# A change to a kernel

A Trainium2 kernel in raw Bass. Each change is traced through the code before it is run; then its result is given, and at the end why.

## The inputs

From the reference program:

~~~python
kernel_name = 'mk_early_fusion_d2_tok_img768_r4_1d703c'
~~~

The reference program's inputs, by name, type and shape:

~~~text
x: float32 [32, 3, 128, 128]
txt: float32 [32, 32, 192]
L0_tok_weight: float32 [192, 3, 16, 16]
L0_tok_move_bias: float32 [3]
L0_attn_Wq: float32 [192, 192]
L0_attn_bq: float32 [192]
L0_attn_Wk: float32 [192, 192]
L0_attn_bk: float32 [192]
L0_attn_Wv: float32 [192, 192]
L0_attn_bv: float32 [192]
L0_attn_Wo: float32 [192, 192]
L0_attn_bo: float32 [192]
L0_ffn_slots: float32 [64, 192]
L0_ffn_scale: float32 [64]
L0_ffn_fc1_weight: float32 [64, 192, 768]
L0_ffn_fc1_bias: float32 [64, 768]
L0_ffn_fc2_weight: float32 [64, 768, 192]
L0_ffn_fc2_bias: float32 [64, 192]
L0_ffn_norm_weight: float32 [192]
L1_attn_Wq: float32 [192, 192]
L1_attn_Wk: float32 [192, 192]
L1_attn_Wv: float32 [192, 192]
L1_ffn_Wr: float32 [192, 8]
L1_ffn_W1: float32 [8, 192, 768]
L1_ffn_b1: float32 [8, 768]
L1_ffn_W2: float32 [8, 768, 192]
L1_ffn_b2: float32 [8, 192]
~~~

## The kernel

This version passes the check below. Parts that the changes do not touch are left out, as marked.

~~~python
from contextlib import ExitStack
import itertools
import math
import numpy as np
import concourse.bass as bass
from concourse import mybir
F32 = mybir.dt.float32
BF16 = mybir.dt.bfloat16
F32R = mybir.dt.float32r
ALU = mybir.AluOpType
ACT = mybir.ActivationFunctionType
AX = mybir.AxisListType
B = 32
T_IMG, T_TXT = 64, 32
T = T_IMG + T_TXT
D = 192
HALF = D // 2
PATCH, CIN = 16, 3
KP = CIN * PATCH * PATCH
KC = KP // 128
NH, DH = 12, 16
HH = NH // 2
HPAD = 32
# ... lines 24 to 26 left out
def slot_rows():
    rows = np.arange(NS)
# ... lines 29 to 33 left out
NS = 64
F = 768
FC = F // 128
GS = 8
NGR = NS // GS
SC = 4
SH = NS // 2
KQ = D // 64
UNIT = 2 * KQ * F
NU = 7
PER = 4
NE = 8
NW1, NW2K = NE * F, NE * D
NW2 = FC * NW2K
# ... lines 48 to 58 stand in the diff
    eng.wait_ge(sem, b * per + per)
def reused(eng, sem, b, depth, per=1):
    if not isinstance(b, int) or b >= depth:
        eng.wait_ge(sem, b * per - (depth - 1) * per)
def steps(eng, n, stages, unroll=UNROLL, depth=UNROLL):
    last = max(lag for _, lag in stages)
    first = -(-(last + depth) // unroll) * unroll
    for t in range(first):
        for stage, lag in stages:
# ... lines 68 to 75 left out
        for stage, lag in stages:
# ... lines 77 to 80 left out
        for stage, lag in stages:
# ... lines 82 to 95 left out
def build(nc, A):
    with ExitStack() as ctx:
        g = Prog(nc)
        def sem(name):
            return ctx.enter_context(nc.semaphore(name))
        def sb(name, shape, dt=F32):
            return ctx.enter_context(nc.sbuf_tensor(name, shape, dt))
# ... lines 103 to 109 stand in the diff
        g.nmr = sb("nmr", [T, B])
        g.lnt = sb("lnt", [T, 4, B])
        g.late = sb("late", [128, 6 * D + 4 * D + T + 2 * NE])
        g.a1 = dict(zip(("wqkv", "cos", "sin", "nsin", "mask", "wr"),
                        carve(g.late, ([HALF, 2, 3 * D], [T, 2 * D], [T, D], [T, D], [T, T], [HALF, 2, NE]))))
        g.s_a1, g.s_means = sem("s_a1"), sem("s_means")
        NF = NU - 2
        assert NW + NW2K == NF * UNIT and 4 * NW2K == B * D
        held = ExitStack()
        g.flat = held.enter_context(nc.sbuf_tensor("flat", [128, NF * UNIT + B * D], F32))
        g.ring = [g.flat[:, u * UNIT:(u + 1) * UNIT] for u in range(NF)]
        g.h = g.flat[0:T, NF * UNIT:].rearrange("p (b d) -> p b d", d=D)
# ... lines 122 to 127 stand in the diff
        with ExitStack() as lists:
            def small(name, shape):
                return lists.enter_context(nc.sbuf_tensor(name, shape, F32))
            with ExitStack() as layer0:
                def small0(name, shape):
                    return layer0.enter_context(nc.sbuf_tensor(name, shape, F32))
# ... lines 134 to 137 left out
                with ExitStack() as weights:
                    def weight(name, shape):
                        return weights.enter_context(nc.sbuf_tensor("a_" + name, shape, F32))
# ... lines 141 to 150 left out
                soft_moe(nc, A, g)
            g.clear_sems()
            held.close()
            expert_weights(nc, g, held)
            g.lg = small("t_lg", [T, B, NE])
            g.colsum = small("t_colsum", [T, NE])
            g.iota, g.padrow = small("iota", [128, 128]), small("padrow", [128, 2])
            g.before, g.tokid = small("before", [T, T]), small("tokid", [T, B])
            g.s_rw = g.phase_sem("s_rw")
            attention1(nc, A, g)
            route(nc, A, g)
        expert_tiles(nc, A, g)
        held.close()
def carve(whole, shapes):
    at = 0
    for rows, *rest in shapes:
        size = math.prod(rest)
        part = whole[0:rows, at:at + size]
        yield part if len(rest) == 1 else part.rearrange("p (a b) -> p a b", a=rest[0]) if len(rest) == 2 else (
            part.rearrange("p (a b c) -> p a b c", a=rest[0], b=rest[1]))
        at += size
def layernorm_scale(eng_v, eng_s, g, s):
    st = g.stats
    mean, half_diff, var, sq = (g.lnt[:, i, :] for i in range(4))
    if eng_v is not None:
        v = eng_v
        v.tensor_tensor(mean, st[:, :, 1], st[:, :, 4], ALU.add).then_inc(s, 1)
        v.tensor_tensor(half_diff, st[:, :, 1], st[:, :, 4], ALU.subtract).then_inc(s, 1)
# ... lines 179 to 192 left out
def expert_weights(nc, g, held):
    def halves(name, shape):
        return held.enter_context(nc.sbuf_tensor("w_" + name, shape, F32R))
    names = ("a", "b", *range(FC))
    size = {n: NW1 if n in ("a", "b") else NW2K for n in names}
# ... lines 198 to 214 stand in the diff
        if gr + 1 < NGR:
            pairs.append((gr + 1, 0))
        pairs.append((gr, 2))
    return [(gr, part + i) for gr, part in pairs for i in range(2)]
ORDER = use_order()
TURN = {unit: u for u, unit in enumerate(ORDER)}
def load_unit(sp, A, g, u):
    gr, part = ORDER[u]
# ... lines 223 to 231 left out
def load_attention0(sp, A, g):
    w = g.a0
    sp.dma_start(w["sl"][:, :], A["slots"]).then_inc(g.s_slw, 16)
    sp.dma_start(w["sl_scale"][:, :], A["slot_scale"].unsqueeze(1)).then_inc(g.s_slw, 16)
    sp.dma_start(g.nw[:, :], A["norm_w"].unsqueeze(0).broadcast_to([T, D])).then_inc(g.s_slw, 16)
# ... lines 237 to 243 left out
def attention0(nc, A, g):
    CH = 4
    NQ = B // CH
    NU_ROWS = 12
    LAG = 5
    LAST = B + LAG + 5
    NTOKI = B * T_IMG
    CHT = 512
    NCH = NTOKI // CHT
    TPC = CHT // 128
    SPC = CHT // T_IMG
    with ExitStack() as ctx:
        def sem(name):
            return g.phase_sem("a_" + name)
        def sb(name, shape, dt=F32):
            return ctx.enter_context(nc.sbuf_tensor("a_" + name, shape, dt))
# ... lines 260 to 264 left out
        last = g.ring[NU - 2]
# ... lines 266 to 294 left out
        s_x = [sem(f"x{c}") for c in range(NCH)]
# ... lines 296 to 300 left out
        s_xn, s_bo, s_xTp, s_xTs, s_qp, s_kp, s_vp, s_qs, s_ks, s_vs = (
            sem(n) for n in ("xn", "bo", "xTp", "xTs", "qp", "kp", "vp", "qs", "ks", "vs"))
        s_sc, s_mx, s_sub, s_exp, s_sum = (sem(n) for n in ("sc", "mx", "sub", "exp", "sum"))
# ... lines 304 to 332 left out
        def wide(small, n):
            return small.unsqueeze(2).broadcast_to([small.shape[0], small.shape[1], n])
# ... lines 335 to 394 left out
            def add_bias(b):
                pool.wait_ge(s_xn, b + 1)
                pool.tensor_tensor(g.h[:, b, :], g.h[:, b, :], bo[:, :], ALU.add).then_inc(s_bo, 1)
# ... lines 398 to 490 left out
                def stage(b):
                    act.wait_ge(s_pTp, b * NG + r + 1)
                    if b >= 1:
                        act.wait_ge(s_oTp, b)
                    act.activation(pT[:, r, :, :], bank_pT(b, r).rearrange("p (h t) -> p h t", t=T), ACT.Copy).then_inc(s_pTs, 1)
# ... lines 496 to 768 left out
            def turn(r):
                def stage(b):
                    if r == 0:
                        pe.wait_ge(s_exp, b + 1)
                    if b == B - 1:
                        pe.wait_ge(s_pTs, b * NG)
                    elif b or r:
                        pe.wait_ge(s_pTs, b * NG + r)
                    for j in range(HG):
                        mm = pe.transpose(bank_pT(b, r)[:, j * T:(j + 1) * T], p[:, b % 2, r * HG + j, :], g.ident[0:T, 0:T])
                    mm.then_inc(s_pTp, 1)
                return stage
# ... lines 781 to 895 left out
        def sb(name, shape, dt=F32):
            return ctx.enter_context(nc.sbuf_tensor("m_" + name, shape, dt))
# ... lines 898 to 900 left out
def slot_ffn(nc, A, g):
    with ExitStack() as ctx:
        def sem(name):
            return g.phase_sem("f_" + name)
        def sb(name, shape, dt=F32):
            return ctx.enter_context(nc.sbuf_tensor("f_" + name, shape, dt))
        NCK = 2 * FC
        N2 = F // 2
        hid = sb("hid", [128, 2, F])
# ... lines 910 to 916 left out
        s_b1, s_b2, s_h1, s_hid_a, s_hid_v, s_hTp, s_hb, s_gelu, s_y2p, s_y2s = (
            sem(n) for n in ("b1", "b2", "h1", "hid_a", "hid_v", "hTp", "hb", "gelu", "y2p", "y2s"))
        b_h = [[g.ps[:, 2 * n + r, 0:N2] for r in range(2)] for n in range(2)]
        b_hT = [g.ps[:, 4 + q, :] for q in range(3)]
        b_y = g.ps[:, 7, 0:2 * D].rearrange("p (m d) -> p m d", m=4)
# ... lines 922 to 974 left out
            def add_bias(gr):
                for q in range(3):
                    v.wait_ge(s_hTp, 3 * gr + q + 1)
                    if gr >= 1:
                        v.wait_ge(s_y2p, 2 * gr)
                    v.tensor_tensor(hT[:, 4 * q:4 * q + 4, :].rearrange("p k (c b) -> p k c b", c=SC),
                                    b_hT[q].rearrange("p (k c b) -> p k c b", k=4, c=SC),
                                    b1[:, gr, 4 * q:4 * q + 4, :].unsqueeze(3).broadcast_to([128, 4, SC, B]),
                                    ALU.add).then_inc(s_hb, 1)
# ... lines 984 to 999 left out
        def _(pe):
# ... lines 1001 to 1004 left out
            def first(gr):
                w1 = [landed(gr, i).rearrange("p (c k f) -> p c k f", c=2, k=KQ) for i in range(2)]
                if gr >= 1:
                    pe.wait_ge(s_hid_a, 2 * gr)
                    pe.wait_ge(s_hid_v, 2 * gr)
                for n in range(2):
                    for k in range(KQ):
                        for c in range(SC):
                            for r in range(2):
                                rows = slice(64 * r, 64 * r + 64)
                                mm = pe.matmul(b_h[n][r][B * c:B * (c + 1), :], g.yT[rows, k, SC * gr + c, :],
                                               w1[c // 2][rows, c % 2, k, n * N2:(n + 1) * N2],
                                               start=(k == 0), stop=(k == KQ - 1), tile_position=(64 * r, B * c))
                    mm.then_inc(s_h1, 1)
            def turn(gr):
                pe.wait_ge(s_hid_a, 2 * gr + 2)
                pe.wait_ge(s_hid_v, 2 * gr + 2)
                for q in range(3):
                    if gr >= 1:
                        pe.wait_ge(s_hb, 3 * (gr - 1) + q + 1)
                    for m in range(4):
                        r, k = (4 * q + m) // FC, (4 * q + m) % FC
                        mm = pe.transpose(b_hT[q][:, 128 * m:128 * (m + 1)], hid[:, r, 128 * k:128 * (k + 1)], g.ident[:, :])
                    mm.then_inc(s_hTp, 1)
            def second(gr):
                for r in range(2):
                    w2 = landed(gr, 2 + r).rearrange("p (c k d) -> p c k d", c=SC, k=FC)
                    pe.wait_ge(s_gelu, 3 * gr + 2 + r)
                    if gr >= 1:
                        pe.wait_ge(s_y2s, gr)
                    for j in range(2):
                        for k in range(FC):
                            for quad in range(4):
                                c, half = 2 * j + quad % 2, quad // 2
                                mm = pe.matmul(b_y[32 * quad:32 * quad + 32, 2 * r + j, :],
                                               hT[:, FC * r + k, B * c:B * (c + 1)],
                                               w2[:, c, k, half * HALF:(half + 1) * HALF], start=(k == 0),
                                               stop=(k == FC - 1), tile_position=(0, 32 * quad))
                    mm.then_inc(s_y2p, 1)
# ... lines 1044 to 1051 left out
            for part, bank in enumerate(b_mean):
                at = 2 * D * part
# ... lines 1054 to 1056 left out
def attention1(nc, A, g):
    with ExitStack() as ctx:
        def sem(name):
            return g.phase_sem("b_" + name)
        def sb(name, shape, dt=F32):
            return ctx.enter_context(nc.sbuf_tensor("b_" + name, shape, dt))
# ... lines 1063 to 1074 left out
        s_keep, s_hTp, s_hTs, s_gp, s_gs, s_ones = (
            sem(n) for n in ("keep", "hTp", "hTs", "gp", "gs", "ones"))
        (s_xTp, s_xTs, s_qk, s_v, s_vs, s_ra, s_rot, s_rTp, s_rTs, s_sc, s_msk, s_mx, s_nm, s_exp, s_rs,
         s_pTp, s_pTs, s_o, s_res, s_st, s_ln) = (sem(n) for n in (
             "xTp", "xTs", "qk", "v", "vs", "ra", "rot", "rTp", "rTs", "sc", "msk", "mx", "nm", "exp", "rs",
             "pTp", "pTs", "o", "res", "st", "ln"))
        b_x = g.ps[0:HALF, 0, 0:2 * T].rearrange("p (k t) -> p k t", k=2)
# ... lines 1082 to 1087 left out
        b_hT = g.ps[0:HALF, 7, 0:2 * T].rearrange("p (k t) -> p k t", k=2)
# ... lines 1089 to 1093 left out
        PART = 8
        s_cmm, s_cres, s_cst, s_lnv, s_lnl, s_lnr, s_csp, s_css, s_wc = (
            sem(n) for n in ("cmm", "cres", "cst", "lnv", "lnl", "lnr", "csp", "css", "wc"))
        block = ctx.enter_context(nc.Block())
        @block.sync
        def _(sp):
            sp.wait_ge(s_cmm, B)
            sp.dma_start(g.iota[:, :], A["iota"]).then_inc(g.s_rw, 16)
            sp.dma_start(g.padrow[:, :], A["padrow"]).then_inc(g.s_rw, 16)
# ... lines 1103 to 1108 stand in the diff
                v.wait_ge(s_cmm, b + 1)
                two = g.h[:, b, :].rearrange("p (two d) -> p two d", two=2)
                v.tensor_tensor(two, g.ps[0:T, 2 * (b % NB):2 * (b % NB) + 2, 0:HALF], two, ALU.add).then_inc(s_cres, 1)
# ... lines 1112 to 1114 left out
            def variance(c):
                part = slice(c * PART, (c + 1) * PART)
# ... lines 1117 to 1119 left out
                v.tensor_tensor(half_diff, st[:, :, 1], st[:, :, 4], ALU.subtract).then_inc(s_lnv, 1)
# ... lines 1121 to 1126 left out
            def rotate(b, i):
# ... lines 1128 to 1132 left out
                scale = g.rstd[:, bass.ds(b, 1)]
# ... lines 1134 to 1174 left out
        def _(pool):
# ... lines 1176 to 1187 left out
            def split_low(b, i):
                n = b - SPLIT_AT
                if 0 <= n < len(g.pieces):
                    _, full, hi, lo = g.pieces[n]
# ... lines 1192 to 1251 left out
        def _(pe):
            for b in range(B):
                if b >= NB:
                    pe.wait_ge(s_cres, b - NB + 1)
                for half in range(2):
                    rows = slice(NS * half, NS * half + NS)
# ... lines 1258 to 1298 left out
            def turn_h(b, i):
# ... lines 1300 to 1304 left out
                mm.then_inc(s_hTp, 1)
# ... lines 1306 to 1320 left out
def route(nc, A, g):
    with ExitStack() as ctx:
        def sem(name):
            return g.phase_sem("r1_" + name)
        def sb(name, shape, dt=F32):
            return ctx.enter_context(nc.sbuf_tensor("r1_" + name, shape, dt))
        iota, padrow, before, tokid = g.iota, g.padrow, g.before, g.tokid
        ones = sb("ones", [T, 256])
        m = sb("m", [T, 2, B])
# ... lines 1330 to 1336 stand in the diff
        place = sb("place", [T, 2, B])
        tile = sb("tile", [T, 2, B])
        row = sb("row", [T, 2, B])
        NP = 8
        PART = NPAIR // NP
        b1s = sb("b1s", [128, NE * F // 128])
        b1_hi = sb("b1_hi", [128, NE * F // 128], F32R)
        b1_lo = sb("b1_lo", [128, NE * F // 128], F32R)
        s_b1, s_b1h, s_b1l = sem("b1"), sem("b1h"), sem("b1l")
        ohp = sb("ohp", [T, 2, PART, 128], F32R)
# ... lines 1347 to 1353 stand in the diff
        MAGIC = 1.5 * 2 ** 23
        b_intra = g.ps[0:T, 0, 0:256].rearrange("p (e b) -> p e b", e=NE)
        b_cnt = g.ps[0:T, 1, 0:256].rearrange("p (e b) -> p e b", e=NE)
        b_list = g.ps[:, 2, 0:4 * NTILES].rearrange("p (c n) -> p c n", c=4)
        block = ctx.enter_context(nc.Block())
        @block.sync
        def _(sp):
            sp.dma_start(A["out"][0:NTOK, :].rearrange("(b t) d -> t b d", t=T), g.h[:, :, :]).then_inc(s_h, 16)
            sp.dma_start(b1s[:, :], A["moe_b1"].rearrange("e (q f) -> (e q) f", f=NE * F // 128)).then_inc(s_b1, 16)
            sp.wait_ge(s_zero, 1)
            sp.dma_start(A["out"][NTOK:NTOK + 128, :], zero[:, 0:D]).then_inc(s_tab, 16)
            sp.dma_start(A["xtab"][NTOK:NTOK + 128, :], zero[:, :]).then_inc(s_tab, 16)
            rows = A["xtab"][0:NTOK, :].rearrange("(b t) d -> t b d", t=T)
            for q in range(4):
                sp.wait_ge(s_norm, (q + 1) * B // 4)
                part = slice(q * B // 4, (q + 1) * B // 4)
                sp.dma_start(rows[:, part, 0:D], g.h[:, part, :]).then_inc(s_tab, 16)
                sp.dma_start(rows[:, part, D:DX], g.h[:, part, 2 * 64:D]).then_inc(s_tab, 16)
            sp.wait_ge(s_tab, 10 * 16)
            sp.wait_ge(g.s_b1r, 32)
        @block.gpsimd
        def _(pool):
            pool.memset(ones[:, :], 1.0).then_inc(s_ones, 1)
            pool.memset(zero[:, :], 0.0).then_inc(s_zero, 1)
# ... lines 1378 to 1387 stand in the diff
                pool.wait_ge(s_occ, q + 1)
                occ = info[:, q % 2, :, 0, :].bitcast(F32)
                cols = slice(PART * (q % half), PART * (q % half) + PART)
                pool.tensor_tensor(info[:, q % 2, :, 1, :], occ, tokid[:, cols].unsqueeze(2).broadcast_to([T, PART, NTILES]),
                                   ALU.mult).then_inc(s_info, 1)
                pool.tensor_tensor(info[:, q % 2, :, 3, :], occ, c_lo[:, q // half, cols].bitcast(F32).unsqueeze(
                    2).broadcast_to([T, PART, NTILES]), ALU.mult).then_inc(s_info, 1)
        @block.scalar
        def _(act):
# ... lines 1397 to 1399 left out
            act.activation(b1_hi[:, :], b1s[:, :], ACT.Copy).then_inc(s_b1h, 1)
            act.wait_ge(s_h, 16)
            with act.Fori(0, B // UNROLL) as j:
                for i in range(UNROLL):
                    hb = g.h[:, bass.ds(j * UNROLL + i, 1), :]
                    act.activation(hb, hb, ACT.Identity, scale=g.rstd[:, bass.ds(j * UNROLL + i, 1)],
                                   bias=g.nmr[:, bass.ds(j * UNROLL + i, 1)]).then_inc(s_norm, 1)
            act.wait_ge(s_tab, 10 * 16)
            for _, full, hi, _ in g.late_pieces:
                act.activation(hi, full, ACT.Copy).then_inc(g.s_hi, 1)
        @block.vector
        def _(v):
            done = [0]
            def link(ins):
                done[0] += 1
                ins.then_inc(s_v, 1)
                v.wait_ge(s_v, done[0])
            def wide(x, n):
                return x.unsqueeze(2).broadcast_to([x.shape[0], x.shape[1], n])
# ... lines 1419 to 1434 left out
            v.tensor_tensor(ex[:, :], m[:, 1, :], m[:, 0, :], ALU.subtract).then_inc(s_d, 1)
# ... lines 1436 to 1444 left out
            upto_, n_, tiles, ctiles, shift = (e8[:, i, :] for i in range(5))
            start = e8[:, 5, :]
            link(v.tensor_copy(upto_, cum[:, :, B - 1]))
# ... lines 1448 to 1459 stand in the diff
            for k in range(2):
                link(v.tensor_tensor(key[:, :, :], pos[:, :, :].rearrange("p e b -> p b e"), oh[:, k, :, :], ALU.mult))
                link(v.tensor_reduce(place[:, k, :], key[:, :, :], AX.X, ALU.add))
# ... lines 1463 to 1469 left out
            v.tensor_tensor(c_lo[:, :, :], c[:, :, :], c_hi[:, :, :].bitcast(F32), ALU.subtract).then_inc(s_clo, 1)
            for q in range(NP):
                cols = slice(PART * q, PART * q + PART)
                if q >= 2:
                    v.wait_ge(s_part, q - 1)
                v.tensor_tensor(info[:, q % 2, :, 0, :], iota[0:T, 0:NTILES].unsqueeze(1).broadcast_to([T, PART, NTILES]),
                                wide(flat(tile)[:, cols], NTILES), ALU.is_equal).then_inc(s_occ, 1)
                v.tensor_tensor(ohp[:, q % 2, :, :], iota[0:T, :].unsqueeze(1).broadcast_to([T, PART, 128]),
                                wide(flat(row)[:, cols], 128), ALU.is_equal).then_inc(s_ohp, 1)
# ... lines 1479 to 1486 stand in the diff
            link(v.tensor_copy(lst[:, 0, :], b_list[:, 0, :]))
            link(v.scalar_tensor_tensor(lst[:, 1, :], lst[:, 0, :], padrow[:, 1:2], b_list[:, 1, :], ALU.mult, ALU.add))
            link(v.tensor_scalar(g.idx[:, :], lst[:, 1, :], padrow[:, 0:1], None, ALU.add))
            link(v.tensor_copy(g.cw[:, :], b_list[:, 2, :]))
            link(v.tensor_tensor(g.cw[:, :], b_list[:, 3, :], g.cw[:, :], ALU.add))
        @block.tensor
        def _(pe):
            pe.wait_ge(s_both, 1)
# ... lines 1495 to 1497 left out
            for q in range(NP):
                pe.wait_ge(s_ohp, 2 * q + 2)
                pe.wait_ge(s_info, 2 * q + 2)
                for j in range(PART):
                    mm = pe.matmul(b_list, ohp[:, q % 2, j, :], info[:, q % 2, j, :, :], start=(q == 0 and j == 0),
                                   stop=(q == NP - 1 and j == PART - 1))
                mm.then_inc(s_list if q == NP - 1 else s_part, 1)
def expert_tiles(nc, A, g):
    with ExitStack() as ctx:
        def sem(name):
# ... lines 1508 to 1548 stand in the diff
                if t == NX - 1:
                    for n in on_pool:
# ... lines 1551 to 1585 stand in the diff
                v.wait_ge(g.s_hi, n_early + n + 1)
                _, full, hi, lo = g.late_pieces[n]
                v.tensor_tensor(lo, full, hi.bitcast(F32), ALU.subtract).then_inc(s_lo_v, 1)
# ... lines 1589 to 1670 stand in the diff
    xs = np.zeros_like(x)
    xs[:, :, 1:, 1:] = x[:, :, :-1, :-1]
# ... lines 1673 to 1676 left out
    q = {
# ... lines 1678 to 1680 left out
        "tok_move": np.tile(a["L0_tok_move_bias"], KP // CIN).reshape(KC, 128).T,
# ... lines 1682 to 1689 left out
    rows = slot_rows()
# ... lines 1691 to 1703 left out
    q["causal"] = np.where(np.tril(np.ones((T, T), bool)), 0.0, -1e30).astype(np.float32)
    q["a1_wqkv"] = np.concatenate([a["L1_attn_Wq"], a["L1_attn_Wk"], a["L1_attn_Wv"]], 1)
    q.update({"moe_wr": a["L1_ffn_Wr"], "moe_b1": a["L1_ffn_b1"], "moe_b2": a["L1_ffn_b2"]})
    w1, w2 = a["L1_ffn_W1"].transpose(1, 0, 2).reshape(D, NW1), a["L1_ffn_W2"]
    q["moe_w"] = np.concatenate([w1[:128], np.concatenate([w1[128:], w1[128:]], 0),
                                 w2.reshape(NE, FC, 128, D).transpose(2, 1, 0, 3).reshape(128, NW2)], 1)
    q["iota"] = np.tile(np.arange(128, dtype=np.float32), (128, 1))
    pad = NTOK + np.arange(128, dtype=np.float32)
    q["padrow"] = np.stack([pad, -pad], 1)
    q["before"] = np.triu(np.ones((T, T), np.float32), 1)
    q["tokid"] = (np.arange(T)[:, None] + T * np.arange(B)[None, :]).astype(np.float32)
    wo = np.zeros((2, HG, 2, DH, D), np.float32)
    heads = a["L0_attn_Wo"].reshape(NH, DH, D)
    for r in range(NG):
        for s in range(HG):
            wo[r // 2, s, r % 2] = heads[head_at(r, s)]
    q["a0_wo"] = wo.reshape(2 * 128, D)
    return {k: np.ascontiguousarray(v) for k, v in q.items()}
def declare(nc, arrays):
    A = {k: nc.dram_tensor(f"in_{k}", v.shape, mybir.dt.from_np(v.dtype), kind="ExternalInput").ap()
# ... lines 1724 to 1729 stand in the diff
    from concourse.bass_utils import run_bass_kernel_spmd as run
    arrays = lay_out(inputs)
# ... lines 1732 to 1735 left out
~~~

## The check

Each version is built for the chip and then run in the instruction-level simulator with its race detector on. The run must end, and the outputs must be finite and agree with the reference within bounds. A version can fail by a data race, a semaphore race, a deadlock, NaN or inf, wrong values, a read of memory that it has not written, or a refusal by the build. The simulator fills memory that was never written with NaN and refuses most reads of bytes that still belong to an earlier tile.

## Change 1, to the kernel above

~~~diff
--- before.py
+++ after.py
@@ -48,11 +48,14 @@
 NW = 2 * NW1 + NW2
 PIECE = F
 DX = 4 * 64
-NTILES = 55
+MT = 256
+NWB = 4
+NTB = 31
+NTILES = 2 * NTB
 NTOK = B * T
 NX = 4
 NPAIR = 2 * B
-assert NTILES >= (2 * NTOK + NE * 127) // 128 and UNIT == SC * FC * D
+assert NTB >= (2 * NTOK + NE * (MT - 1)) // MT and UNIT == SC * FC * D
 EPS = 1e-5
 UNROLL = 4
 def item(eng, sem, b, per=1):
@@ -103,7 +106,7 @@
         g.ident = sb("ident", [128, 128])
         g.idx = sb("idx", [128, NTILES], mybir.dt.uint32)
         g.cw = sb("cw", [128, NTILES])
-        g.te = sb("te", [128, NTILES], mybir.dt.int32)
+        g.te = sb("te", [128, NTB], mybir.dt.int32)
         g.s_const = sem("s_const")
         g.stats = sb("stats", [T, B, 6])
         g.rstd = sb("rstd", [T, B])
@@ -122,6 +125,8 @@
         g.s_e, g.s_hi, g.s_lo, g.s_top, g.s_b1r = (sem(n) for n in ("s_e", "s_hi", "s_lo", "s_top", "s_b1r"))
         g.s_x = [sem(f"s_x{i}") for i in range(NX)]
         g.s_add = sem("s_add")
+        g.s_w1d = sem("s_w1d")
+        g.s_w1 = [sem(f"s_w1_{i}") for i in range(NWB)]
         g.s_ring = [sem(f"s_ring{i}") for i in range(NU)]
         psum = ctx.enter_context(nc.psum_tensor("psum", [128, 8, 512], F32))
         g.ps = psum
@@ -198,17 +203,17 @@
     full = {n: g.flat[:, at:at + size[n]] for n, at in zip(names, itertools.accumulate(size.values(), initial=0))}
     lo = {n: halves(f"lo_{n}", [128, size[n]])[:, :] for n in ("a", "b")}
     pairs = halves("pairs", [128, 2, FC, NW2K])
-    hi = {n: halves(f"hi_{n}", [128, size[n]])[:, :] for n in ("a", "b")}
+    last = halves("hi_ab", [128, 2 * NW1])
+    hi = {n: last[:, i * NW1:(i + 1) * NW1] for i, n in enumerate(("a", "b"))}
+    g.w1_buf = [last[:, i * 4 * F:(i + 1) * 4 * F].rearrange("p (m f) -> p m f", m=4) for i in range(NWB)]
     for k in range(FC):
         lo[k], hi[k] = pairs[:, 0, k, :], pairs[:, 1, k, :]
-    g.w_lo = {n: lo[n].rearrange("p (e f) -> p e f", e=NE) for n in ("a", "b")}
-    g.w_hi = {n: hi[n].rearrange("p (e f) -> p e f", e=NE) for n in ("a", "b")}
+    g.w1_parts = [part.rearrange("p (e f) -> p e f", e=NE) for part in (lo["a"], hi["a"], lo["b"], hi["b"])]
     g.w_pairs = pairs[:, :, :, :].rearrange("p two k (e d) -> p two k e d", e=NE)
     def pieces(some):
         return [(n == "b", *(w[n][:, c:c + PIECE] for w in (full, hi, lo))) for n in some for c in range(0, size[n], PIECE)]
     g.pieces = pieces(("b", "a", 0, FC - 1))
     g.late_pieces = pieces(range(1, FC - 1))
-    g.b1_rows = hi["b"][64:66, :]
 def use_order():
     pairs = [(0, 0)]
     for gr in range(NGR):
@@ -1103,6 +1108,16 @@
             sp.dma_start(g.before[:, :], A["before"]).then_inc(g.s_rw, 16)
             sp.dma_start(g.tokid[:, :], A["tokid"]).then_inc(g.s_rw, 16)
             sp.dma_start(g.flat[:, 0:NW], A["moe_w"]).then_inc(g.s_e, 16)
+            for first, (low, high) in ((2, (2, 3)), (0, (0, 1))):
+                done = NE if first else 2 * NE
+                sp.wait_ge(g.s_hi, done)
+                sp.wait_ge(g.s_lo, done)
+                if first:
+                    sp.wait_ge(g.s_top, NE)
+                for m in (low, high):
+                    rows = 64 if m == 3 else 128
+                    sp.dma_start(A["w1tab"][:, 0:rows, m * F:(m + 1) * F].rearrange("e p f -> p e f"),
+                                 g.w1_parts[m][0:rows, :, :].bitcast(F32)).then_inc(g.s_w1d, 16)
         @block.vector
         def _(v):
             def add_slots(b):
@@ -1330,7 +1345,7 @@
         ex = sb("ex", [T, B])
         c = sb("c", [T, 2, B])
         key, oh, both, cnt, cum, zero, tef, lst = carve(g.late, (
-            [T, B, NE], [T, 2, B, NE], [T, B, NE], [T, NE, B], [T, NE, B], [128, DX], [T, NTILES], [128, 2, NTILES]))
+            [T, B, NE], [T, 2, B, NE], [T, B, NE], [T, NE, B], [T, NE, B], [128, DX], [T, NTB], [128, 2, NTILES]))
         lg2 = cum[:, :, :].rearrange("p e b -> p (e b)").rearrange("p (b e) -> p b e", e=NE)
         pos = cum
         e8 = sb("e8", [T, 6, NE])
@@ -1347,7 +1362,7 @@
         info = sb("info", [T, 2, PART, 4, NTILES], F32R)
         c_hi = sb("c_hi", [T, 2, B], F32R)
         c_lo = sb("c_lo", [T, 2, B], F32R)
-        tge = sb("tge", [T, NTILES, NE])
+        tge = key[:, 0:NTB, :]
         s_h, s_zero, s_norm, s_tab = (sem(n) for n in ("h", "zero", "norm", "tab"))
         s_ones, s_v, s_d, s_ex, s_both, s_pre, s_occ, s_info, s_ohp, s_part, s_chi, s_clo, s_list = (
             sem(n) for n in ("ones", "v", "d", "ex", "both", "pre", "occ", "info", "ohp", "part", "chi", "clo", "list"))
@@ -1378,10 +1393,9 @@
             pool.wait_ge(s_b1h, 1)
             pool.tensor_tensor(b1_lo[:, :], b1s[:, :], b1_hi[:, :].bitcast(F32), ALU.subtract).then_inc(s_b1l, 1)
             pool.wait_ge(s_b1l, 1)
-            pool.wait_ge(g.s_lo, len(g.pieces))
-            pool.wait_ge(g.s_top, sum(p[0] for p in g.pieces))
             for i, row in enumerate((b1_hi, b1_lo)):
-                pool.dma_start(g.b1_rows[i:i + 1, :].rearrange("a (p f) -> a p f", p=128), row[:, :]).then_inc(g.s_b1r, 16)
+                pool.dma_start(A["w1tab"][:, 64 + i, 3 * F:4 * F].rearrange("e (q f) -> e q f", q=16),
+                               row[:, :].bitcast(F32)).then_inc(g.s_b1r, 16)
             pool.wait_ge(s_clo, 1)
             half = NP // 2
             for q in range(NP):
@@ -1448,12 +1462,12 @@
             link(v.memset(start, 0.0))
             link(v.tensor_copy(e8[:, 5, 1:NE], e8[:, 0, 0:NE - 1]))
             link(v.tensor_tensor(n_, upto_, start, ALU.subtract))
-            link(v.tensor_scalar(tiles, n_, 1.0 / 128, 127.0 / 128 - 0.5 + 1.0 / 256, ALU.mult, ALU.add))
+            link(v.tensor_scalar(tiles, n_, 1.0 / MT, (MT - 1.0) / MT - 0.5 + 0.5 / MT, ALU.mult, ALU.add))
             link(v.tensor_scalar(tiles, tiles, MAGIC, None, ALU.add))
             link(v.tensor_scalar(tiles, tiles, -MAGIC, None, ALU.add))
             link(v.tensor_tensor_scan(ctiles, ones[:, 0:NE], tiles, 0.0, ALU.mult, ALU.add))
             link(v.tensor_tensor(shift, ctiles, tiles, ALU.subtract))
-            link(v.scalar_tensor_tensor(shift, shift, 128.0, start, ALU.mult, ALU.subtract))
+            link(v.scalar_tensor_tensor(shift, shift, float(MT), start, ALU.mult, ALU.subtract))
             link(v.tensor_tensor(pos[:, :, :], cum[:, :, :], cnt[:, :, :], ALU.subtract))
             link(v.tensor_tensor(pos[:, :, :], b_intra, pos[:, :, :], ALU.add))
             link(v.tensor_tensor(pos[:, :, :], pos[:, :, :], wide(shift, B), ALU.add))
@@ -1479,8 +1493,8 @@
                 v.wait_ge(s_occ, q + 1)
                 v.tensor_tensor(info[:, q % 2, :, 2, :], info[:, q % 2, :, 0, :].bitcast(F32),
                                 wide(flat(c_hi)[:, cols].bitcast(F32), NTILES), ALU.mult).then_inc(s_ohp, 1)
-            link(v.tensor_tensor(tge[:, :, :], wide(iota[0:T, 0:NTILES], NE),
-                                 ctiles.unsqueeze(1).broadcast_to([T, NTILES, NE]), ALU.is_ge))
+            link(v.tensor_tensor(tge[:, :, :], wide(iota[0:T, 0:NTB], NE),
+                                 ctiles.unsqueeze(1).broadcast_to([T, NTB, NE]), ALU.is_ge))
             link(v.tensor_reduce(tef[:, :], tge[:, :, :], AX.X, ALU.add))
             link(v.tensor_scalar(g.te[0:T, :], tef[:, :], float(NE - 1), None, ALU.min))
             v.wait_ge(s_list, 1)
@@ -1508,41 +1522,49 @@
             return g.phase_sem("x_" + name)
         def sb(name, shape, dt=F32):
             return ctx.enter_context(nc.sbuf_tensor("x_" + name, shape, dt))
-        N2 = F // 2
-        xg = sb("xg", [128, NX, DX])
-        one = sb("one", [128, 128])
-        x_hi = sb("x_hi", [128, 2, 128], F32R)
-        x_lo = sb("x_lo", [128, 2, 128], F32R)
-        hid = sb("hid", [128, F])
-        h_hi = sb("h_hi", [128, FC, 128], F32R)
-        h_lo = sb("h_lo", [128, FC, 128], F32R)
+        NF1 = 3
+        NYS = 4
+        BEHIND = 10
+        xg, ys = carve(g.late, ([128, NX, DX], [128, NYS, D]))
+        one = sb("one", [128, 256])
+        x_hi = sb("x_hi", [128, 2, 2, MT], F32R)
+        x_lo = sb("x_lo", [128, 2, 2, MT], F32R)
+        h_hi = sb("h_hi", [128, FC, MT], F32R)
+        h_lo = sb("h_lo", [128, FC, MT], F32R)
         b2 = sb("b2", [128, NE, D])
-        ys = sb("ys", [128, 2, D])
-        (s_b2, s_mem, s_one, s_lo_v, s_sum, s_xTp, s_xh, s_xl, s_h1, s_r0, s_r1, s_hTp, s_hh, s_hl, s_y, s_ya, s_ys) = (
-            sem(n) for n in ("b2", "mem", "one", "lo_v", "sum", "xTp", "xh", "xl", "h1", "r0", "r1", "hTp", "hh", "hl", "y", "ya",
-                             "ys"))
+        (s_b2, s_mem, s_one, s_lo_v, s_sum, s_xTp, s_xh, s_xl, s_h1, s_hh, s_hl, s_y, s_ya, s_ys) = (
+            sem(n) for n in ("b2", "mem", "one", "lo_v", "sum", "xTp", "xh", "xl", "h1", "hh", "hl", "y", "ya", "ys"))
         s_x, s_add = g.s_x, g.s_add
-        b_x = g.ps[:, 0, 0:256].rearrange("p (k t) -> p k t", k=2)
-        b_h = [g.ps[:, 1 + n, 0:N2] for n in range(2)]
-        b_hT = [g.ps[:, 3 + n, 0:3 * 128].rearrange("p (k t) -> p k t", k=3) for n in range(2)]
-        b_y = [g.ps[:, 5 + i, 0:2 * D].rearrange("p (two d) -> p two d", two=2) for i in range(2)]
+        b_x = g.ps[:, 0, 0:2 * MT].rearrange("p (k t) -> p k t", k=2)
+        b_f = [g.ps[:, 1 + n, 0:MT] for n in range(NF1)]
+        b_y = [[g.ps[:, 4 + 2 * i + half, 0:2 * D].rearrange("p (two d) -> p two d", two=2) for half in range(2)]
+               for i in range(2)]
         n_early = len(g.pieces)
         on_pool = [n for n in range(len(g.late_pieces)) if n % 2 == 1]
         on_vector = [n for n in range(len(g.late_pieces)) if n % 2 == 0]
         block = ctx.enter_context(nc.Block())
         @block.sync
         def _(sp):
-            sp.dma_start(b2[:, :, :], A["moe_b2"].unsqueeze(0).broadcast_to([128, NE, D])).then_inc(s_b2, 16)
+            sp.wait_ge(g.s_w1d, 4 * 16)
+            sp.wait_ge(g.s_b1r, 32)
+            for i in range(NTB):
+                e = sp.value_load(g.te[0:1, i:i + 1], min_val=0, max_val=NE - 1)
+                if i >= NWB:
+                    sp.wait_ge(s_h1, (i - NWB + 1) * FC)
+                sp.dma_start(g.w1_buf[i % NWB].bitcast(F32), A["w1tab"][bass.ds(e, 1), :, :].rearrange("a p (m f) -> p (a m) f", m=4)
+                             ).then_inc(g.s_w1[i % NWB], 16)
+                if i == 0:
+                    sp.dma_start(b2[:, :, :], A["moe_b2"].unsqueeze(0).broadcast_to([128, NE, D])).then_inc(s_b2, 16)
         @block.gpsimd
         def _(pool):
             pool.memset(one[:, :], 1.0).then_inc(s_mem, 1)
             pool.wait_ge(s_mem, 1)
-            pool.tensor_copy(x_lo[64:128, 1, :], one[64:128, :]).then_inc(s_one, 1)
-            pool.wait_ge(s_one, 1)
-            for t in range(NTILES + 4):
+            for n in range(2):
+                pool.tensor_copy(x_lo[64:128, n, 1, :], one[64:128, :]).then_inc(s_one, 1)
+            for t in range(NTILES + BEHIND):
                 if t < NTILES:
                     if t >= NX:
-                        pool.wait_ge(s_xTp, t - NX + 1)
+                        pool.wait_ge(s_xTp, (t - NX) // 2 + 1)
                     pool.indirect_dma_start(out=xg[:, t % NX, :], out_offset=None, in_=A["xtab"][:, :],
                                             in_offset=bass.IndirectOffsetOnAxis(ap=g.idx[:, t:t + 1], axis=0)
                                             ).then_inc(s_x[t % NX], 16)
@@ -1551,35 +1573,36 @@
                         pool.wait_ge(g.s_hi, n_early + n + 1)
                         _, full, hi, lo = g.late_pieces[n]
                         pool.tensor_tensor(lo, full, hi.bitcast(F32), ALU.subtract).then_inc(g.s_lo, 1)
-                i = t - 4
+                i = t - BEHIND
                 if i >= 0:
                     pool.wait_ge(s_ys, i + 1)
-                    if i >= 1:
-                        pool.wait_ge(s_add, 16 * i)
+                    if i >= 2:
+                        pool.wait_ge(s_add, 32 * (i // 2))
                     pool.indirect_dma_start(out=A["out"][:, :],
                                             out_offset=bass.IndirectOffsetOnAxis(ap=g.idx[:, i:i + 1], axis=0),
-                                            in_=ys[:, i % 2, :], in_offset=None, compute_op=ALU.add).then_inc(s_add, 16)
+                                            in_=ys[:, i % NYS, :], in_offset=None, compute_op=ALU.add).then_inc(s_add, 16)
             pool.wait_ge(s_add, 16 * NTILES)
         @block.scalar
         def _(act):
             def x_copy(i, u):
                 item(act, s_xTp, i)
-                reused(act, s_h1, i, 1, 2)
-                act.activation(x_hi[:, :, :], b_x, ACT.Copy).then_inc(s_xh, 1)
-            def relu(i, u):
-                reused(act, s_hTp, i, 1, 2)
-                act.wait_ge(s_h1, i * 2 + 1)
-                act.activation(hid[:, 0:N2], b_h[0], ACT.Relu).then_inc(s_r0, 1)
-            def turn_copy(i, u):
-                reused(act, s_y, i, 1)
-                for n in range(2):
-                    act.wait_ge(s_hTp, i * 2 + n + 1)
-                    act.activation(h_hi[:, 3 * n:3 * n + 3, :], b_hT[n], ACT.Copy).then_inc(s_hh, 1)
-            def weigh(i, u):
-                item(act, s_ya, i)
-                act.activation(ys[:, u % 2, :], ys[:, u % 2, :], ACT.Copy,
-                               scale=g.cw[:, bass.ds(i, 1)]).then_inc(s_ys, 1)
-            steps(act, NTILES, [(relu, 1), (x_copy, 0), (turn_copy, 1), (weigh, 2)])
+                reused(act, s_h1, i, 2, FC)
+                act.activation(x_hi[:, u % 2, :, :], b_x, ACT.Copy).then_inc(s_xh, 1)
+            def relu(k):
+                def stage(i, u):
+                    act.wait_ge(s_h1, i * FC + k + 1)
+                    if not isinstance(i, int) or i >= 1:
+                        act.wait_ge(s_y, i * FC + (k + 1 - FC))
+                    act.activation(h_hi[:, k, :], b_f[k % NF1], ACT.Relu).then_inc(s_hh, 1)
+                return stage
+            def weigh(half):
+                def stage(i, u):
+                    act.wait_ge(s_ya, i * 2 + half + 1)
+                    out = ys[:, (2 * u + half) % NYS, :]
+                    act.activation(out, out, ACT.Copy, scale=g.cw[:, bass.ds(i * 2 + half, 1)]).then_inc(s_ys, 1)
+                return stage
+            steps(act, NTB, [(relu(0), 1), (relu(1), 1), (x_copy, 0), (weigh(0), 3), (relu(2), 1), (weigh(1), 3),
+                             (relu(3), 1), (relu(4), 1), (relu(5), 1)])
         @block.vector
         def _(v):
             for n in on_vector:
@@ -1589,82 +1612,89 @@
             v.wait_ge(s_b2, 16)
             def x_rest(i, u):
                 item(v, s_xh, i)
-                v.tensor_tensor(x_lo[:, 0, :], b_x[:, 0, :], x_hi[:, 0, :].bitcast(F32), ALU.subtract)
-                v.tensor_tensor(x_lo[0:64, 1, :], b_x[0:64, 1, :], x_hi[0:64, 1, :].bitcast(F32),
+                v.tensor_tensor(x_lo[:, u % 2, 0, :], b_x[:, 0, :], x_hi[:, u % 2, 0, :].bitcast(F32), ALU.subtract)
+                v.tensor_tensor(x_lo[0:64, u % 2, 1, :], b_x[0:64, 1, :], x_hi[0:64, u % 2, 1, :].bitcast(F32),
                                 ALU.subtract).then_inc(s_xl, 1)
-            def relu(i, u):
-                reused(v, s_hTp, i, 1, 2)
-                v.wait_ge(s_h1, i * 2 + 2)
-                v.tensor_scalar(hid[:, N2:F], b_h[1], 0.0, None, ALU.max).then_inc(s_r1, 1)
-            def turn_rest(i, u):
-                for n in range(2):
-                    v.wait_ge(s_hh, i * 2 + n + 1)
-                    v.tensor_tensor(h_lo[:, 3 * n:3 * n + 3, :], b_hT[n], h_hi[:, 3 * n:3 * n + 3, :].bitcast(F32),
-                                    ALU.subtract).then_inc(s_hl, 1)
-            def add_bias(i, u):
-                e = v.value_load(g.te[0:1, bass.ds(i, 1)], min_val=0, max_val=NE - 1)
-                item(v, s_y, i)
-                if not isinstance(i, int) or i >= 2:
-                    v.wait_ge(s_add, i * 16 - 16)
-                v.tensor_tensor(ys[:, u % 2, :].unsqueeze(1), b_y[u % 2][:, 0, :].unsqueeze(1), b2[:, bass.ds(e, 1), :],
-                                ALU.add).then_inc(s_sum, 1)
-                item(v, s_sum, i)
-                v.tensor_tensor(ys[:, u % 2, :], b_y[u % 2][:, 1, :], ys[:, u % 2, :], ALU.add).then_inc(s_ya, 1)
-            steps(v, NTILES, [(relu, 1), (x_rest, 0), (turn_rest, 1), (add_bias, 2)])
+            def relu_rest(k):
+                def stage(i, u):
+                    v.wait_ge(s_hh, i * FC + k + 1)
+                    v.scalar_tensor_tensor(h_lo[:, k, :], b_f[k % NF1], 0.0, h_hi[:, k, :].bitcast(F32),
+                                           ALU.max, ALU.subtract).then_inc(s_hl, 1)
+                return stage
+            def add_bias(half):
+                def stage(i, u):
+                    e = v.value_load(g.te[0:1, bass.ds(i, 1)], min_val=0, max_val=NE - 1)
+                    item(v, s_y, i, FC)
+                    if not isinstance(i, int) or i >= 2:
+                        v.wait_ge(s_add, i * 32 + (16 * (half + 1) - 16 * NYS))
+                    out, bank = ys[:, (2 * u + half) % NYS, :], b_y[u % 2][half]
+                    v.tensor_tensor(out.unsqueeze(1), bank[:, 0, :].unsqueeze(1), b2[:, bass.ds(e, 1), :],
+                                    ALU.add).then_inc(s_sum, 1)
+                    v.wait_ge(s_sum, i * 2 + half + 1)
+                    v.tensor_tensor(out, bank[:, 1, :], out, ALU.add).then_inc(s_ya, 1)
+                return stage
+            steps(v, NTB, [(add_bias(0), 3), (relu_rest(0), 1), (relu_rest(1), 1), (x_rest, 0), (add_bias(1), 3),
+                           (relu_rest(2), 1), (relu_rest(3), 1), (relu_rest(4), 1), (relu_rest(5), 1)])
         @block.tensor
         def _(pe):
-            pe.wait_ge(s_one, 1)
-            pe.wait_ge(g.s_lo, n_early)
-            pe.wait_ge(g.s_b1r, 32)
+            pe.wait_ge(s_one, 2)
             regs = [pe.alloc_register(f"tile_expert{u}") for u in range(UNROLL)]
             def pick(i, u):
                 pe.reg_load(regs[u], g.te[0:1, bass.ds(i, 1)])
             def expert(u):
                 return pe.snap(regs[u], min_val=0, max_val=NE - 1)
-            def weights(w, rows, e, cols):
-                return w[0:rows, bass.ds(e, 1), cols].rearrange("p a f -> p (a f)")
             def transpose_x(i, u):
-                if isinstance(i, int):
-                    pe.wait_ge(s_x[u], 16 * (i // NX + 1))
-                else:
-                    pe.wait_ge(s_x[u], (i - u) * (16 // NX) + 16)
+                at = 2 * (u % 2)
+                for half in range(2):
+                    if isinstance(i, int):
+                        pe.wait_ge(s_x[at + half], 16 * (i // 2 + 1))
+                    else:
+                        pe.wait_ge(s_x[at + half], (i - u) * 8 + (16 * (u // 2) + 16))
                 reused(pe, s_xl, i, 1)
                 for k in range(2):
-                    mm = pe.transpose(b_x[:, k, :], xg[:, u, k * 128:(k + 1) * 128], g.ident[:, :])
+                    for half in range(2):
+                        mm = pe.transpose(b_x[:, k, 128 * half:128 * half + 128], xg[:, at + half, k * 128:(k + 1) * 128],
+                                          g.ident[:, :])
                 mm.then_inc(s_xTp, 1)
-            def first(i, u):
-                e = expert(u)
-                item(pe, s_xl, i)
-                terms = ((x_hi, 0, g.w_lo["a"], 128), (x_hi, 0, g.w_hi["a"], 128), (x_lo, 0, g.w_hi["a"], 128),
-                         (x_hi, 1, g.w_lo["b"], 128), (x_lo, 1, g.w_hi["b"], 66))
-                for n in range(2):
-                    for m, (x, k, w, rows) in enumerate(terms):
-                        mm = pe.matmul(b_h[n], x[0:rows, k, :], weights(w, rows, e, slice(n * N2, (n + 1) * N2)),
+            def first(k):
+                def stage(i, u):
+                    w = g.w1_buf[u % NWB]
+                    cols = slice(128 * k, 128 * k + 128)
+                    if k == 0:
+                        item(pe, s_xl, i)
+                        if isinstance(i, int):
+                            pe.wait_ge(g.s_w1[i % NWB], 16 * (i // NWB + 1))
+                        else:
+                            pe.wait_ge(g.s_w1[u % NWB], (i - u) * (16 // NWB) + 16)
+                    if not isinstance(i, int) or i * FC + k >= NF1:
+                        pe.wait_ge(s_hl, i * FC + (k + 1 - NF1))
+                    terms = ((x_hi, 0, 0, 128), (x_hi, 0, 1, 128), (x_lo, 0, 1, 128), (x_hi, 1, 2, 128), (x_lo, 1, 3, 66))
+                    for m, (x, c, part, rows) in enumerate(terms):
+                        mm = pe.matmul(b_f[k % NF1], w[0:rows, part, cols], x[0:rows, u % 2, c, :],
                                        start=(m == 0), stop=(m == len(terms) - 1))
                     mm.then_inc(s_h1, 1)
-            def turn(i, u):
-                item(pe, s_r0, i)
-                item(pe, s_r1, i)
-                reused(pe, s_hl, i, 1, 2)
-                for n in range(2):
-                    for k in range(3):
-                        c = 3 * n + k
-                        mm = pe.transpose(b_hT[n][:, k, :], hid[:, c * 128:(c + 1) * 128], g.ident[:, :])
-                    mm.then_inc(s_hTp, 1)
-            def second(i, u):
-                if isinstance(i, int) and i == 0:
-                    pe.wait_ge(g.s_lo, n_early + len(on_pool))
-                    pe.wait_ge(s_lo_v, len(on_vector))
-                e = expert(u)
-                reused(pe, s_ya, i, 2)
-                for k in range(FC):
-                    pe.wait_ge(s_hl, i * 2 + k // 3 + 1)
-                    pe.matmul(b_y[u % 2], h_hi[:, k, :], g.w_pairs[:, :, k, bass.ds(e, 1), :].rearrange("p two a d -> p two (a d)"),
-                              start=(k == 0), stop=False)
-                    mm = pe.matmul(b_y[u % 2][:, 1, :], h_lo[:, k, :], g.w_pairs[:, 1, k, bass.ds(e, 1), :].rearrange(
-                        "p a d -> p (a d)"), start=False, stop=(k == FC - 1))
-                mm.then_inc(s_y, 1)
-            steps(pe, NTILES, [(pick, 0), (transpose_x, 0), (second, 2), (turn, 1), (first, 0)])
+                return stage
+            def second(k):
+                def stage(i, u):
+                    if isinstance(i, int) and i == 0 and k == 0:
+                        pe.wait_ge(g.s_lo, n_early + len(on_pool))
+                        pe.wait_ge(s_lo_v, len(on_vector))
+                    e = expert(u)
+                    if k == 0:
+                        reused(pe, s_ya, i, 2, 2)
+                    pe.wait_ge(s_hl, i * FC + k + 1)
+                    for half in range(2):
+                        part, bank = slice(128 * half, 128 * half + 128), b_y[u % 2][half]
+                        pe.matmul(bank, h_hi[:, k, part],
+                                  g.w_pairs[:, :, k, bass.ds(e, 1), :].rearrange("p two a d -> p two (a d)"),
+                                  start=(k == 0), stop=False)
+                        mm = pe.matmul(bank[:, 1, :], h_lo[:, k, part], g.w_pairs[:, 1, k, bass.ds(e, 1), :].rearrange(
+                            "p a d -> p (a d)"), start=False, stop=(k == FC - 1))
+                    mm.then_inc(s_y, 1)
+                return stage
+            steps(pe, NTB, [(pick, 0), (first(0), 1), (second(0), 2), (first(1), 1), (second(1), 2), (transpose_x, 0),
+                            (first(2), 1), (second(2), 2), (first(3), 1), (second(3), 2), (first(4), 1), (second(4), 2),
+                            (first(5), 1), (second(5), 2)])
 def lay_out(i):
     a = {k: np.asarray(v) for k, v in i.items()}
     x = a["x"]
@@ -1724,6 +1754,7 @@
          for k, v in arrays.items()}
     A["out"] = nc.dram_tensor("out_h", (NTOK + 128, D), F32, kind="ExternalOutput").ap()
     A["xtab"] = nc.dram_tensor("xtab", (NTOK + 128, DX), F32, kind="Internal").ap()
+    A["w1tab"] = nc.dram_tensor("w1tab", (NE, 128, 4 * F), F32, kind="Internal").ap()
     return A
 def kernel(**inputs):
     import concourse.bacc as bacc
~~~

### Trace

1. Hunks in order.
 - Constants: MT=256, NTB=31, NTILES=62, NWB=4.
 - `g.te` becomes [128,31]; `s_w1d` and four `s_w1` semaphores are new.
 - `expert_weights`: hi a and hi b become one tensor `hi_ab`, viewed as four `w1_buf`.
 - attention1 sync: four DMAs dump the weight parts to DRAM `w1tab`.
 - route: `tef`, `lst`, `tge` and `info` are resized, `tge` lies in `key`, b1 rows go to `w1tab`, and tile arithmetic uses MT.
 - expert_tiles: new layouts, PSUM banks 0 to 7, four `ys` slots, paired scatters on `s_add`, streamed w1.
 - `declare`: `w1tab` (8,128,3072).

2. Constants. `(2*3072 + 8*255)//256` = 8184//256 = 31, so the assert holds. In `tiles`, the additive term is 255/256 - 0.5 + 1/512. n=1 gives about 0.502, rounding to 1; n=256 gives about 1.498, rounding to 1; n=0 gives about 0.498, rounding to 0.

3. Space.
 - `info` is 2\*8\*4\*62\*4 = 15872 B against 14080, so +1792. The old `tge` of 55\*8\*4 = 1760 B goes.
 - `idx` and `cw` add 28 B each, and `te` loses 96 B. Net about -8 B.
 - The `g.late` carve in route is 256+512+256+256+256+256+31+124 = 1947 words, against 1152+768+96+16 = 2032. In expert_tiles it is 1024+768 = 1792.
 - `hi_ab` has the bytes of the former two tensors, allocated last as before.

4. Does `tge` overwrite a live `key`? Its last readers are linked ops in the `for k in range(2)` loop, each followed by a wait on `s_v`. `key[:, 0:31, :]` fits in 32 rows.

5. The dump. `pieces(("b","a",...))` has 8 pieces for b, then 8 for a. The first pass waits `s_hi`, `s_lo` and `s_top` at 8, the second waits for 16. Which engines increment `s_hi` in attention1 is left out. The load side waits `s_w1d` at 4*16, the full total, before `w1_buf` overwrites `hi_ab`. `s_b1r` at 32 covers the bias rows. Late pieces live in `pairs`, not `hi_ab`.

6. Unwritten DRAM. Part 3 gets rows 0:64 from sync and rows 64 and 65 from Pool. Rows 66 to 127 are never written, yet `A["w1tab"][bass.ds(e, 1), :, :]` copies all 128 rows. The matmul term `(x_lo, 1, 3, 66)` consumes only 66, so NaN reaches SBUF but no arithmetic. Whether the simulator objects to a copy alone is not settled by printed lines; this stays open as a lesser risk.

7. The bias DMA pairs a [8,16,48] destination with a [128,48] source. The counts agree, 6144 each, in the same element order. The passing code paired [1,128,48] with [128,48], so exact shape equality was not demanded there, which does not prove the new form legal. This is a small build risk.

8. Gathers. Pool at t=4 and t=5 waits `s_xTp` 1, at t=6 waits 2: slots 0,1 then 2,3 are freed per tile. In PE's looped form, i=4j+u waits 32j+16*(u//2)+16, equal to 16*(i//2+1). Each slot has its own semaphore.

9. w1 buffers. At i=4, sync waits `s_h1` at 6, all six chunks of tile 0. PE waits `s_w1[u]` at 16*(i//4+1). Only one DMA per semaphore is in flight, since the next needs the tile consumed.

10. PSUM and the x pipeline. `b_x` fills bank 0 with 512 fp32; `b_f` uses banks 1 to 3, `b_y` banks 4 to 7. `first(k)` waits `s_hl` at 6i+k-2, so the chunk three back has been read by ACT and then by DVE. `x_copy` waits `s_h1` at 6(i-1), so tile i-2 has left that half of `x_hi`. `relu` waits `s_y` at 6i+k-5, freeing chunk k of tile i-1.

11. Deadlock. `add_bias(0)` of tile i needs scatter 2(i-2). Pool reaches it at t=2i+6, where the gather needs `s_xTp` = i+2. PE has transposed tile i+2 by step i+2, before DVE's step i+3 blocks. For half 1, t=2i+7 needs i+2 as well. The last tile, 30, needs scatters 56 and 57, reached by the same arithmetic. No cycle appears.

12. The scatters. The old code waited `s_add` 16*i before each scatter, so one was in flight. The new lines are `if i >= 2: pool.wait_ge(s_add, 32 * (i // 2))`. Scatter 0 goes after `s_ys` 1, scatter 1 after `s_ys` 2, neither waiting on `s_add`; scatter 2 waits for 32. Scatters 0 and 1 can therefore be in flight together, both incrementing `s_add`.

13. Who waits between them? DVE: `v.wait_ge(s_add, i * 32 + (16 * (half + 1) - 16 * NYS))`. At i=2, half=0 the value is 64+16-64 = 16. It guards `ys` slot 0, read by scatter 0. The Trainium skill's DMA page says each of 16 engines posts its own +1, and two DMAs sharing a semaphore can fill the count before the earlier has landed. Eight from scatter 0 plus eight from scatter 1 meet 16 while scatter 0 may still read slot 0. At i=3 the value is 48, with scatters 2 and 3 in flight: the same. Half 1 waits 32 or 64, a full pair, which is sound.

14. Does another line order scatter 0 ahead of that wait? `s_ys` and `s_ya` concern only computation. Pool's wait for 32 precedes scatter 2 but is not waited on by DVE's slot 0 write. Same-queue issue does not help: the skill states that DMAs through one engine are not ordered by completion.

15. DRAM side. The two halves of a full tile name distinct tokens. Pad entries are built from `padrow`, `NTOK + arange(128)`, so position p pads to row NTOK+p in either half. All-pad tiles at the tail make both halves accumulate into the same 128 rows with no wait between. The skill warns that such accumulates can lose an addition. The lines that compute `cw` for pads are partly left out, but the overlap stands. It comes later than tile 2, unless the detector treats all of `out` as touched.

16. Weighing. The ambiguous wait of 16 at tile 2 exists on every build and is met before the tail pad overlap; the overlap and the early `ys` write are data races behind it. The unwritten rows and the unequal DMA shapes rank below. The forecast is a semaphore race on `s_add`, with a data race as the nearest alternative.

Verdict before the run: it fails with a semaphore race (chance of passing: 33 in 100).

### Result

The version produced NaN or inf.

~~~text
NonfiniteError: w1tab has 47616 nan elements, 12.109375%
~~~

## Trying a fix

Step 6 found it: 47616 is 62 * 768, the unwritten rows 66 to 127 of part 3 in one expert's 128 by 3072 slice of `w1tab` (12.109375%). Those rows need finite bytes before the load; dumping written `lo["b"]` rows there leaves the load and its counts alone.

~~~diff
--- before.py
+++ after.py
@@ -1115,4 +1115,6 @@
                 if first:
                     sp.wait_ge(g.s_top, NE)
+                    sp.dma_start(A["w1tab"][:, 66:128, 3 * F:4 * F].rearrange("e p f -> p e f"),
+                                 g.w1_parts[2][66:128, :, :].bitcast(F32)).then_inc(g.s_w1d, 16)
                 for m in (low, high):
                     rows = 64 if m == 3 else 128
@@ -1546,5 +1548,5 @@
         @block.sync
         def _(sp):
-            sp.wait_ge(g.s_w1d, 4 * 16)
+            sp.wait_ge(g.s_w1d, 5 * 16)
             sp.wait_ge(g.s_b1r, 32)
             for i in range(NTB):
~~~

The added DMA fills rows 66 to 127 for all 8 experts, disjoint from sync's rows 0 to 63 and Pool's rows 64 and 65. Its source is complete after the `s_top` wait, and the load now waits for five dumps, 80. No SBUF is added and the matmul still reads 66 rows. The main risk is what the NaN hid: the wait for 16 on `s_add` with two scatters in flight, and pad rows shared by both halves. Chance of passing: 42 in 100.

The patched version failed with a data race.

~~~text
RaceCondition: Serialization hazard (Pool instruction with Q7 core 0 reading SBUF partitions 64-79 then Pool instruction with Q7 core 4 reading SBUF partitions 64-79): the earlier instruction is Pool instruction #280 and engine Pool is only synchronized with Pool instructions through #278 when the current instruction issues; two Q7 cores both reading, or both writing, the same 16 SBUF partitions at the same time can corrupt data and hang the Pool engine (seen on trn2 hardware). Make the Pool engine wait for the earlier instruction's completion before it issues the current one.
Earlier instruction:
I-10632 :  PL TensorCopy out=[dt.float32r@x_x_lo_set+66304:[[1024, 64], [1, 256]]] in=[dt.float32@x_one_set+16384:[[256, 64], [1, 256]]]  update:S[x_one]++1
Current instruction:
[cut]
~~~

### A second try, on top of the first

The NaN report is gone; a fault it hid now shows. Pool #280 is a copy of `one[64:128, :]` into `x_lo`, where core 0 reads partitions 64-79. Pool is synchronized only through #278. The current instruction is cut; by the message, core 4 reads those partitions in it. The change dropped `pool.wait_ge(s_one, 1)` and made two copies, so Pool must wait for 2 after them. Both copies use one core mapping and need no wait between. Steps 13 and 15 also hold: the wait for 16 can be met by increments of scatters 0 and 1 mixed, and all-pad halves accumulate into the same rows. The line `pool.wait_ge(s_add, 32 * (i // 2))` allows both; one scatter at a time closes both, so that line alone is restored.

~~~diff
--- before.py
+++ after.py
@@ -1564,4 +1564,5 @@
             for n in range(2):
                 pool.tensor_copy(x_lo[64:128, n, 1, :], one[64:128, :]).then_inc(s_one, 1)
+            pool.wait_ge(s_one, 2)
             for t in range(NTILES + BEHIND):
                 if t < NTILES:
@@ -1579,6 +1580,6 @@
                 if i >= 0:
                     pool.wait_ge(s_ys, i + 1)
-                    if i >= 2:
-                        pool.wait_ge(s_add, 32 * (i // 2))
+                    if i >= 1:
+                        pool.wait_ge(s_add, 16 * i)
                     pool.indirect_dma_start(out=A["out"][:, :],
                                             out_offset=bass.IndirectOffsetOnAxis(ap=g.idx[:, i:i + 1], axis=0),
~~~

Waiting for both copies orders every later Pool instruction behind them, so core 4 cannot meet core 0. With 16 * i before scatter i, each later increment follows those DVE counted, and pad rows are never accumulated twice at once. Neither wait can deadlock: the copies are already issued, and the scatters depend on nothing later. A further race or wrong value hidden elsewhere in the new tile pipeline is the remaining risk. Chance of passing: 77 in 100.

The patched version passed the check.

The run confirms that filling rows 66 to 127 and waiting for both copies remove the two reported faults; it was not run on a chip. That the wait on `s_top` makes rows 66 to 127 of `lo["b"]` complete rests partly on lines left out; the run reports nothing against it. The `s_add` hunk was never tested alone. It also adds more order than needed: the halves of a full tile name distinct tokens, yet their scatters no longer overlap. A whole-pair wait in `add_bias(0)` would mend the ambiguous count, though not the shared pad rows.

## Why change 1 failed

For the first fault the check's text decides: memory that was never written may as a rule not be read, and the run shows that a DMA source counts. Before the change these weights stayed in SBUF and the matmul took 66 rows; no DMA read them. On a chip this fault does no harm: the only use of part 3 is the term `(x_lo, 1, 3, 66)`. The added dump therefore only satisfies the check, and changes no value that a matmul reads.

The second fault has another rule. In a Pool compute instruction the Q7 cores are counted from the operand's start partition, so two instructions with different starts can put two cores on the same 16 partitions. Program order does not hold the second back; the Trainium skill's GPSIMD page says that consecutive Pool instructions are no barrier between the cores. The removed `pool.wait_ge(s_one, 1)` had supplied that order. This hazard is real on trn2.

The trace in hindsight. Step 6 found the rows and the copy, then left them open: "Whether the simulator objects to a copy alone is not settled". The check names a read of memory never written as a failure, and a DMA that copies 128 rows is a read. Step 16 then ranked it below the `s_add` wait, although the load at i = 0 happens on every schedule and precedes tile 2.

The trace also passed over a removed line. It followed what the new waits count, but not that `pool.wait_ge(s_one, 1)` was gone after a copy that starts at partition 64. The second run reported that.

The wait of 16 in step 13 is a real ambiguity: scatter 1's increments are ordered neither after scatter 0's nor after that wait. Neither failed run reported it, and the patched version no longer has two scatters in flight. Step 15 drew the pad overlap too narrowly: an expert's last tile with fewer than 128 real entries has pads at the same positions in both halves, so its "It comes later than tile 2" is not shown by the printed lines. Whether either would have been reported was not run.

To carry over. When a table in DRAM is written by parts and read back whole, count the rows each part writes against the rows the load covers, even those no matmul uses; a DMA source counts as a read for this check. When a diff removes a wait between two Pool compute instructions, compare the start partitions of their operands.
